# A change to a kernel

A Trainium2 kernel in Tile for eight cores. Each change is traced through the code before it is run; then its result is given, and at the end why.

## The inputs

From the reference program:

~~~python
kernel_name = 'mk_prb_d1_jaxref_r4_43d43f'
_drawn_inputs = setup_float32
def setup_float32(seed: int=0):
    np.random.seed(seed)
    _w = jnp.asarray
    def _L0_attn_setup():
        import jax, jax.numpy as jnp
        import numpy as np
        DIM = 256
        B, S = (4, 1024)
        key = jax.random.key(0)
        ks = jax.random.split(key, 7)
        s = 1.0 / np.sqrt(DIM)
        return {'x': jax.random.normal(ks[0], (B, S, DIM), dtype=jnp.float32), 'wq': jax.random.uniform(ks[1], (DIM, DIM), minval=-s, maxval=s, dtype=jnp.float32), 'bq': jax.random.uniform(ks[2], (DIM,), minval=-s, maxval=s, dtype=jnp.float32), 'wk': jax.random.uniform(ks[3], (DIM, DIM), minval=-s, maxval=s, dtype=jnp.float32), 'bk': jax.random.uniform(ks[4], (DIM,), minval=-s, maxval=s, dtype=jnp.float32), 'wv': jax.random.uniform(ks[5], (DIM, DIM), minval=-s, maxval=s, dtype=jnp.float32), 'bv': jax.random.uniform(ks[6], (DIM,), minval=-s, maxval=s, dtype=jnp.float32)}
    _L0_attn_in = _L0_attn_setup()
    def _L0_ffn_setup():
        import jax, jax.numpy as jnp
        import numpy as np
        ALPHA = 1.0
        key = jax.random.key(0)
        ks = jax.random.split(key, 7)
        B, S, IN, OUT = (8, 2048, 256, 256)
        RANK, DDIM, UDIM = (4, 100, 50)
        return {'hidden_states': jax.random.normal(ks[0], (B, S, IN), dtype=jnp.float32), 'W': jax.random.normal(ks[1], (OUT, IN), dtype=jnp.float32) * 0.02, 'b': jax.random.normal(ks[2], (OUT,), dtype=jnp.float32) * 0.02, 'lora_down': jax.random.normal(ks[3], (RANK, DDIM), dtype=jnp.float32) * 0.1, 'lora_up': jax.random.normal(ks[4], (UDIM, RANK), dtype=jnp.float32) * 0.1, 'down_aux': jax.random.normal(ks[5], (DDIM, IN), dtype=jnp.float32) * 0.03, 'up_aux': jax.random.normal(ks[6], (OUT, UDIM), dtype=jnp.float32) * 0.03}
    _L0_ffn_in = _L0_ffn_setup()
    _d = {'L0_attn_x': _L0_attn_in['x'], 'L0_attn_wq': _L0_attn_in['wq'], 'L0_attn_bq': _L0_attn_in['bq'], 'L0_attn_wk': _L0_attn_in['wk'], 'L0_attn_bk': _L0_attn_in['bk'], 'L0_attn_wv': _L0_attn_in['wv'], 'L0_attn_bv': _L0_attn_in['bv'], 'L0_ffn_W': _L0_ffn_in['W'], 'L0_ffn_b': _L0_ffn_in['b'], 'L0_ffn_lora_down': _L0_ffn_in['lora_down'], 'L0_ffn_lora_up': _L0_ffn_in['lora_up'], 'L0_ffn_down_aux': _L0_ffn_in['down_aux'], 'L0_ffn_up_aux': _L0_ffn_in['up_aux']}
    _x0 = _d['L0_attn_x']
    _d['L0_attn_x'] = jax.random.normal(jax.random.fold_in(jax.random.key(0), 1), (8, 1024, 256), dtype=_x0.dtype)
    del _x0
    return _d
def setup_float32(seed=0):
    import zlib
    import numpy as np
    out = dict(_drawn_inputs(seed))
    spreads = {}
    factors = {'L0_attn_wq': 4.408,
     'L0_attn_bq': 8.0,
     'L0_attn_wk': 4.331,
     'L0_attn_bk': 64.0,
     'L0_ffn_b': 2.923,
     'L0_ffn_lora_down': 2.965,
     'L0_ffn_lora_up': 3.319,
     'L0_ffn_down_aux': 3.093,
     'L0_ffn_up_aux': 3.071,
     'L0_attn_bv': 3.235}
    for name, (base, spread) in spreads.items():
        noise = np.random.default_rng([zlib.crc32(name.encode()), seed]).standard_normal(out[name].shape)
        drawn = base * np.exp(spread * noise) if base else spread * noise
        out[name] = jnp.asarray(drawn.astype(out[name].dtype))
    for name, factor in factors.items():
        out[name] = (out[name] * factor).astype(out[name].dtype)
    return out
def setup_inputs():
    return {k: jnp.asarray(v).astype(jnp.bfloat16) for k, v in setup_float32(0).items()}
~~~

## The kernel

This version passes the check below.

~~~python
import concourse.bass as bass
import concourse.tile as tile
from concourse import mybir
from concourse.libnrt import PhysicalAddress, get_dma_mask_from_physical, logical_to_physical_core_id
from concourse.kernels.custom_comms.mesh import tile_mesh_allgather_device
from concourse.masks import make_identity
BF = mybir.dt.bfloat16
F32 = mybir.dt.float32
ACT = mybir.ActivationFunctionType
ALU = mybir.AluOpType
AX = mybir.AxisListType
ET = mybir.EngineType
NT = 8
D = 256
GROUPS = (
    (0, 2, ((0, 8),)),
    (2, 1, ((0, 8),)),
    (3, 1, ((0, 8),)),
    (4, 1, ((0, 8),)),
    (5, 1, ((0, 8),)),
    (6, 1, ((0, 2), (2, 4), (4, 8))),
    (7, 1, ((0, 2), (2, 4), (4, 8))),
)
PARTS = [(t0, n, lo, hi) for t0, n, ranges in GROUPS for lo, hi in ranges]
ALL_T, COUNTS = len(PARTS), len(PARTS) + 1
CO = D // 8
def input_shard_spec():
    cores = ("core_a", "core_b", "hbm")
    return {
        "L0_attn_x": (cores, None, None),
        "L0_ffn_W": (cores, None),
        "L0_ffn_up_aux": (cores, None),
    }
def _route(arm, src_rank, dst_rank):
    first = arm.logical - arm.logical % 8
    src = logical_to_physical_core_id(first + src_rank, arm.node_id_4, trn_type="TRN2")
    dst = logical_to_physical_core_id(first + dst_rank, arm.node_id_4, trn_type="TRN2")
    pa = PhysicalAddress.from_phys(dst, node_id=arm.node_id_4)
    return pa, get_dma_mask_from_physical(src, dst)
CHUNKS = ((0, 2), (2, 2), (4, 2), (6, 1), (7, 1))
SHIFT = 24.0
FP = 16
INV_LO, INV_HI = 1e-20, 1e25
def kernel(tc, ins, outs):
    nc = tc.nc
    x, out = ins["L0_attn_x"], outs[0]
    with (
        tc.tile_pool(name="const", bufs=1) as cp,
        tc.tile_pool(name="work", bufs=3) as wp,
        tc.tile_pool(name="ps", bufs=8, space=bass.MemoryType.PSUM) as ps,
    ):
        x_sb = cp.tile([128, NT, D], BF, name="x_sb")
        wq = cp.tile([128, 2, D], BF, name="wq")
        wk = cp.tile([128, 2, D], BF, name="wk")
        wv = cp.tile([128, 2, D], BF, name="wv")
        ww = cp.tile([128, D], BF, name="ww")
        bq = cp.tile([128, 2], BF, name="bq")
        lora = cp.tile([128, 2 * 128 + D + CO], BF, name="lora")
        ldT, lu, da, uaT = lora[:, :128], lora[:, 128:256], lora[:, 256 : 256 + D], lora[:, 256 + D :]
        bvb = cp.tile([128, 2, D], BF, name="bvb")
        bb = cp.tile([128, D], F32, name="bb")
        ident = cp.tile([128, 128], BF, name="ident")
        warm = cp.tile([128, 512], BF, name="warm")
        eps = cp.tile([128, 1], F32, name="eps")
        shift = cp.tile([128, 1], F32, name="shift")
        stats = cp.tile([128, NT, 6], F32, name="stats")
        mv = cp.tile([128, NT, 2], F32, name="mv")
        lnv = cp.tile([128, NT], F32, name="lnv")
        rstd = cp.tile([128, NT], F32, name="rstd")
        xn = cp.tile([128, NT, D], BF, name="xn")
        xnT = cp.tile([128, 2, NT * 128], BF, name="xnT")
        A = cp.tile([128, 2, D], BF, name="A")
        cb = cp.tile([128, 2], F32, name="cb")
        GT = cp.tile([128, 2, NT * 128], BF, name="GT")
        lr = cp.tile([128, D + CO], BF, name="lr")
        wvT = cp.tile([128, 2, D], BF, name="wvT")
        myT = cp.tile([128, 2, CO], BF, name="myT")
        allT = cp.tile([128, 8, 2, CO], BF, name="allT")
        V = cp.tile([128, NT, D + 8], BF, name="V")
        R = cp.tile([128, NT, D], F32, name="R")
        PT = [cp.tile([128, NT, n * 128], BF, name=f"PT{c}") for c, (_, n) in enumerate(CHUNKS)]
        rl = cp.tile([128, NT], F32, name="rl")
        ge = cp.tile([128, NT], F32, name="ge")
        good = cp.tile([128, NT], BF, name="good")
        ones = cp.tile([128, FP], BF, name="ones")
        count = cp.tile([FP, 1], F32, name="count")
        counts = cp.tile([FP, 8], F32, name="counts")
        total_good = cp.tile([FP, 1], F32, name="total_good")
        bad = cp.tile([FP, 1], mybir.dt.int32, name="bad")
        recv = [cp.tile([128, hi - lo, n, D], BF, name=f"recv{p}") for p, (_, n, lo, hi) in enumerate(PARTS)]
        own = {t0 + u: (p, u) for p, (t0, n, lo, _) in enumerate(PARTS) if lo == 0 for u in range(n)}
        o_sb = [recv[own[t][0]][:, 0, own[t][1]] for t in range(NT)]
        out_v = out.rearrange("r (p t) d -> p r (t d)", p=128)
        def load(eng, tile, name, pat=None, **kw):
            src = ins[name]
            eng.dma_start(out=tile, in_=src.rearrange(pat, **kw) if pat else src[:, :])
        def stat(t):
            nc.vector.bn_stats(stats[:, t], x_sb[:, t])
        def aggr(t):
            nc.vector.bn_aggr(mv[:, t], stats[:, t])
        def rs(h):
            ts = slice(2 * h, 2 * h + 2)
            nc.scalar.activation(lnv[:, ts], mv[:, ts, 1], ACT.Ln, bias=eps[:])
            yield
            nc.scalar.activation(rstd[:, ts], lnv[:, ts], ACT.Exp, scale=-0.5)
            yield
        def norm(t, eng):
            eng.tensor_scalar(xn[:, t], x_sb[:, t], mv[:, t, 0:1], rstd[:, t : t + 1], ALU.subtract, ALU.mult)
        pts = {}
        def trans(t):
            h, u = divmod(t, 2)
            if u == 0:
                pts[h] = ps.tile([128, 2, 2, 128], BF, name="pt", tag="ps")
            for c in range(2):
                nc.tensor.transpose(pts[h][:, c, u], xn[:, t, c * 128 : (c + 1) * 128], ident[:])
        def evac(h, copy):
            for c in ((0, 1), (1, 2)) if h == 0 else ((0, 2),):
                cs = slice(*c)
                copy(xnT[:, cs, h * 256 : (h + 1) * 256], pts[h][:, cs].rearrange("p c t s -> p c (t s)"))
        def make_a():
            pa = [ps.tile([128, 512], F32, name="pa", tag="ps") for _ in range(2)]
            for i in range(2):
                for oc in range(2):
                    if i + oc == 2:
                        yield
                    nc.tensor.matmul(pa[i][:, :D], wq[:, oc, i * 128 : (i + 1) * 128], wk[:, oc], start=oc == 0, stop=oc == 1)
                nc.scalar.activation(A[:, i], pa[i][:, :D], ACT.Copy, scale=1.0 / 16)
            yield
        def make_cb():
            pcb = ps.tile([128, 512], F32, name="pcb", tag="ps")
            for j in range(2):
                for oc in range(2):
                    nc.tensor.matmul(
                        pcb[:, j : j + 1], wk[:, oc, j * 128 : (j + 1) * 128], bq[:, oc : oc + 1], start=oc == 0, stop=oc == 1
                    )
            nc.scalar.activation(cb[:], pcb[:, :2], ACT.Copy, scale=1.0 / 16)
        def make_wvT():
            pw = ps.tile([128, 2, 2, 128], F32, name="pwv", tag="ps")
            for ic in range(2):
                for oc in range(2):
                    nc.tensor.matmul(pw[:, ic, oc], wv[:, oc, ic * 128 : (ic + 1) * 128], ident[:], start=True, stop=True)
            nc.scalar.copy(wvT[:].rearrange("p c o -> p (c o)"), pw[:].rearrange("p c o i -> p (c o i)"))
        def make_w():
            pl = ps.tile([128, 512], F32, name="pl", tag="ps")
            nc.tensor.matmul(pl[:, :D], ldT, da, start=True, stop=True)
            yield
            nc.tensor.matmul(pl[:, D : D + CO], lu, uaT, start=True, stop=True)
            pw = ps.tile([128, 2, CO], F32, name="pw", tag="ps")
            for ic in range(2):
                nc.tensor.matmul(pw[:, ic], ww[:, ic * 128 : (ic + 1) * 128], ident[:, :CO], start=ic == 0, stop=False, skip_group_check=True)
            yield
            nc.scalar.copy(lr[:], pl[:, : D + CO])
            yield
            for ic in range(2):
                nc.tensor.matmul(pw[:, ic], lr[:, ic * 128 : (ic + 1) * 128], lr[:, D:], start=False, stop=True, skip_group_check=True)
            yield
            nc.vector.tensor_copy(myT[:], pw[:])
            cc.remote_dma_broadcast_einops(
                allT[:].rearrange("p r c o -> p r (c o)"),
                myT[:].rearrange("p c o -> p (c o)"),
                remote_sem=cc.sems[ALL_T],
                repeat="R p f -> S p R f",
            )
            yield
            cc.wait_inc(cc.sems[ALL_T], 16, acquire=[allT[:]])
            yield
        def make_g(c):
            cs = slice(c * 256, (c + 1) * 256)
            pg = [ps.tile([128, 512], F32, name="pg", tag="ps") for _ in range(2 if c < 2 else 1)]
            pj = [pg[0][:, :256], pg[-1][:, 256:]]
            for j, i in ((0, 0), (1, 0), (0, 1), (1, 1)) if c == 0 else ((0, 0), (0, 1), (1, 0), (1, 1)):
                nc.tensor.matmul(pj[j], A[:, i, j * 128 : (j + 1) * 128], xnT[:, i, cs], start=i == 0, stop=i == 1)
            yield
            nc.scalar.activation(GT[:, 0, cs], pj[0], ACT.Identity, bias=cb[:, 0:1])
            yield
            nc.vector.tensor_scalar(GT[:, 1, cs], pj[1], cb[:, 1:2], None, ALU.add)
            yield
        def scores(c, *units):
            t0, n = CHUNKS[c]
            for u in units:
                keys(c, range(u * 4 // n, (u + 1) * 4 // n))
        def keys(c, ks):
            t0, n = CHUNKS[c]
            cs = slice(t0 * 128, (t0 + n) * 128)
            s = ps.tile([128, 4 // n, n * 128], F32, name="s", tag="ps")[:, : len(ks)]
            for k in ks:
                for j in range(2):
                    nc.tensor.matmul(s[:, k - ks[0]], xnT[:, j, k * 128 : (k + 1) * 128], GT[:, j, cs], start=j == 0, stop=j == 1)
            nc.scalar.activation(PT[c][:, ks[0] : ks[-1] + 1], s, ACT.Exp, bias=shift[:])
        def value(h):
            pv = ps.tile([128, 2, D], F32, name="pv", tag="ps")
            for u in range(2):
                t = 2 * h + u
                for i in range(2):
                    nc.tensor.matmul(pv[:, u], xnT[:, i, t * 128 : (t + 1) * 128], wvT[:, i], start=i == 0, stop=i == 1)
            yield
            nc.vector.tensor_add(V[:, 2 * h : 2 * h + 2, :D], pv[:], bb[:].unsqueeze(1).broadcast_to([128, 2, D]))
            yield
        def ffn(t):
            pf = ps.tile([128, 512], F32, name="pf", tag="ps")
            for i in range(2):
                nc.tensor.matmul(pf[:, :D], xnT[:, i, t * 128 : (t + 1) * 128], allT[:, :, i], start=i == 0, stop=i == 1)
            nc.vector.tensor_add(R[:, t], pf[:, :D], x_sb[:, t])
        with (
            tc.manual_schedule(engines={ET.PE, ET.Activation, ET.DVE, ET.Pool, ET.SP}),
            tc.collective(replica_groups=[list(range(8))], shared_outs=[r[:] for r in (*recv, counts, allT)], sems=COUNTS + 1) as cc,
        ):
            def send(arm, dst, src, sem):
                pa, mask = _route(arm, arm.logical % 8, 0)
                cc.remote_dma(
                    dst,
                    src,
                    remote_sem=sem,
                    pid=pa.pnc,
                    routing_id=pa.rid,
                    dma_engine_mask=mask,
                    local_sem=cc.sems[0],
                )
            def send_tile(arm, t, lo=0, hi=D):
                rank = arm.logical % 8
                for p, (t0, n, r0, r1) in enumerate(PARTS):
                    if t0 <= t < t0 + n and r0 <= rank < r1:
                        send(arm, recv[p][:, rank - r0, t - t0, lo:hi], o_sb[t][:, lo:hi], cc.sems[p])
            def attend(t):
                c = max(i for i, (t0, _) in enumerate(CHUNKS) if t0 <= t)
                u = t - CHUNKS[c][0]
                done = [(p, *part) for p, part in enumerate(PARTS) if part[0] + part[1] == t + 1]
                half = D // 2
                steps = ((0, D, 0, NT),)
                if t == NT - 2:
                    steps = ((half, D, 0, NT), (0, half, 0, NT))
                if t == NT - 1:
                    steps = ((half, D, 0, 6), (0, half, 0, 1), (half, D, 6, NT), (0, half, 1, NT))
                pos, ready = {}, []
                for lo, hi, k0, k1 in steps:
                    if k0 == 0:
                        pos[lo] = ps.tile([128, 512], F32, name="po", tag="ps")
                    po, end = pos[lo], hi + (hi == D)
                    for k in range(k0, k1):
                        nc.tensor.matmul(
                            po[:, lo:end], PT[c][:, k, u * 128 : (u + 1) * 128], V[:, k, lo:end], start=k == 0, stop=k == NT - 1
                        )
                    if k1 < NT:
                        continue
                    if hi == D:
                        nc.vector.reciprocal(rl[:, t : t + 1], po[:, D : D + 1])
                    nc.vector.scalar_tensor_tensor(
                        o_sb[t][:, lo:hi], po[:, lo:hi], rl[:, t : t + 1], R[:, t, lo:hi], ALU.mult, ALU.add
                    )
                    ready.append((lo, hi))
                for arm in tc.SwitchCoreId([ET.Pool, ET.SP] if done else [ET.Pool], n=128):
                    rank = arm.logical % 8
                    if rank == 0:
                        if t == 0:
                            cc.wait_entry_barrier(synchronizes=[])
                        for p, t0, n, lo, hi in done:
                            total = sum(_route(arm, r, 0)[1].bit_count() for r in range(max(lo, 1), hi))
                            total *= n * (1 + (len(steps) > 1))
                            cc.wait_inc(cc.sems[p], total, acquire=[recv[p][:]])
                            nc.sync.dma_start(
                                out=out_v[:, lo:hi, t0 * D : (t0 + n) * D], in_=recv[p][:].rearrange("p r t d -> p r (t d)")
                            )
                    else:
                        for lo, hi in ready:
                            send_tile(arm, t, lo, hi)
            nc.scalar.preload_act_table_set("natural_log_exp_and_others")
            xr = x.rearrange("b (p t) d -> p (b t) d", p=128)
            def load_x(lo):
                nc.sync.dma_start(out=x_sb[:, lo : lo + 2], in_=xr[:, lo : lo + 2])
            nc.vector.memset(warm[:], 0.0)
            nc.vector.memset(lora[:], 0.0)
            make_identity(nc, ident[:])
            nc.gpsimd.memset(ww[CO:64], 0.0)
            nc.gpsimd.memset(ww[64:128], 0.0)
            nc.gpsimd.memset(V[:, :, D : D + 1], 1.0)
            load(nc.gpsimd, lu[:50, :4], "L0_ffn_lora_up")
            load(nc.gpsimd, uaT[:50], "L0_ffn_up_aux", "o u -> u o")
            load_x(0), load_x(2)
            load(nc.sync, wq[:], "L0_attn_wq", "(c p) i -> p c i", p=128)
            load(nc.sync, wk[:], "L0_attn_wk", "(c p) i -> p c i", p=128)
            load_x(4), load_x(6)
            load(nc.sync, wv[:], "L0_attn_wv", "(c p) i -> p c i", p=128)
            load(nc.sync, bq[:], "L0_attn_bq", "(c p) -> p c", p=128)
            nc.sync.dma_start(out=bvb[:, 0], in_=ins["L0_attn_bv"][:].unsqueeze(0).broadcast_to([128, D]))
            nc.sync.dma_start(out=bvb[:, 1], in_=ins["L0_ffn_b"][:].unsqueeze(0).broadcast_to([128, D]))
            load(nc.sync, da[:100], "L0_ffn_down_aux")
            load(nc.sync, ww[:CO], "L0_ffn_W")
            load(nc.sync, ldT[:100, :4], "L0_ffn_lora_down", "r d -> d r")
            nc.gpsimd.memset(ones[:], 1.0)
            nc.vector.memset(eps[:], 1e-5)
            nc.vector.memset(shift[:], -SHIFT)
            dummy = ps.tile([128, 512], F32, name="dummy", tag="ps")
            for _ in range(8):
                nc.tensor.matmul(dummy[:], warm[:, :128], warm[:], start=True, stop=True)
            r0, r1, r2, r3 = map(rs, range(4))
            g0, g1, g2, g3 = map(make_g, range(4))
            v0, v1, v2, v3 = map(value, range(4))
            we = make_w()
            stat(0), stat(1), aggr(0), aggr(1)
            next(r0), next(r0)
            stat(2), stat(3), aggr(2), aggr(3)
            next(r1), next(r1)
            ma = make_a()
            next(ma)
            norm(0, nc.vector), norm(1, nc.vector)
            trans(0), trans(1)
            next(ma)
            stat(4)
            make_cb()
            norm(2, nc.vector)
            aggr(4)
            evac(0, nc.vector.tensor_copy)
            norm(3, nc.vector)
            make_wvT()
            trans(2)
            next(g0)
            trans(3)
            stat(5)
            next(g0), next(g0)
            aggr(5)
            evac(1, nc.vector.tensor_copy)
            next(r2)
            next(v0)
            stat(6), stat(7)
            next(r2)
            scores(0, 0)
            next(g1)
            aggr(6), norm(4, nc.vector), aggr(7), norm(5, nc.vector)
            next(g1), next(g1)
            next(r3), next(r3)
            scores(0, 1)
            next(v1)
            trans(4), trans(5)
            nc.gpsimd.tensor_add(bb[:], bvb[:, 0], bvb[:, 1])
            norm(6, nc.vector), norm(7, nc.vector)
            evac(2, nc.vector.tensor_copy)
            scores(1, 0, 1)
            next(v0)
            trans(6), trans(7)
            evac(3, nc.vector.tensor_copy)
            next(we), next(we), next(we)
            scores(0, 2)
            next(v2)
            next(we)
            next(we)
            next(we)
            next(v1)
            next(v2)
            scores(0, 3)
            next(g2), next(g2), next(g2)
            scores(1, 2)
            next(v3), next(v3)
            scores(1, 3)
            ffn(0)
            attend(0)
            ffn(1)
            attend(1)
            scores(2, 0)
            ffn(2)
            attend(2)
            scores(2, 1)
            next(g3), next(g3), next(g3)
            ffn(3)
            attend(3)
            scores(2, 2, 3)
            ffn(4)
            attend(4)
            ffn(5)
            attend(5)
            scores(3, 0, 1)
            ffn(6)
            scores(4, 0)
            keys(4, range(4, 6))
            attend(6)
            keys(4, range(6, 8))
            ffn(7)
            attend(7)
            nc.vector.tensor_scalar(ge[:], rl[:], INV_LO, None, ALU.is_ge)
            nc.vector.scalar_tensor_tensor(good[:], rl[:], INV_HI, ge[:], ALU.is_le, ALU.mult)
            pg = ps.tile([128, 512], F32, name="pgood", tag="ps")
            nc.tensor.matmul(pg[:FP, :NT], ones[:], good[:], start=True, stop=True)
            nc.vector.tensor_reduce(count[:], pg[:FP, :NT], AX.X, ALU.add)
            cc.remote_dma_broadcast_einops(
                counts[:].unsqueeze(2), count[:], remote_sem=cc.sems[COUNTS], repeat="R p f -> S p R f"
            )
            cc.wait_inc(cc.sems[COUNTS], 16, acquire=[counts[:]])
            for arm in tc.SwitchCoreId([ET.Pool], n=128):
                rank = arm.logical % 8
                if rank:
                    sent = (NT + 2) * _route(arm, rank, 0)[1].bit_count()
                    cc.wait_inc(cc.sems[0], sent, acquire_for_writing=[recv[p][:] for p in sorted({p for p, _ in own.values()})], block_collective=True)
            nc.vector.tensor_reduce(total_good[:], counts[:], AX.X, ALU.add)
            nc.vector.tensor_scalar(bad[:], total_good[:], 8 * NT * 128 - 0.5, None, ALU.is_lt)
        verdict = nc.values_load(bad[0:1, 0:1], min_val=0, max_val=1)
        with tc.If(verdict > 0):
            o_all = cp.tile([128, NT, D], BF, name="o_all")
            every = cp.tile([128, 8, NT * D], BF, name="every")
            for t in range(NT):
                qs = slice(t * 128, (t + 1) * 128)
                ss = [ps.tile([128, 512], F32, name="se", tag="ps") for _ in range(2)]
                mx = wp.tile([128, 2], F32, name="mx")
                nm = wp.tile([128, 1], F32, name="nm")
                for n in range(2):
                    for j in range(2):
                        nc.tensor.matmul(ss[n][:], GT[:, j, qs], xnT[:, j, n * 512 : (n + 1) * 512], start=j == 0, stop=j == 1)
                    nc.vector.tensor_reduce(mx[:, n : n + 1], ss[n][:], AX.X, ALU.max)
                nc.vector.tensor_reduce(nm[:], mx[:], AX.X, ALU.max, negate=True)
                P = wp.tile([128, 1024], BF, name="P")
                l = wp.tile([128, 2], F32, name="l")
                for n in range(2):
                    nc.scalar.activation(P[:, n * 512 : (n + 1) * 512], ss[n][:], ACT.Exp, bias=nm[:], accum_out=l[:, n : n + 1])
                pt = ps.tile([128, 8, 128], BF, name="pte", tag="ps")
                for k in range(NT):
                    nc.tensor.transpose(pt[:, k], P[:, k * 128 : (k + 1) * 128], ident[:])
                PTe = wp.tile([128, 8, 128], BF, name="PTe")
                nc.vector.tensor_copy(PTe[:], pt[:])
                po = ps.tile([128, 512], F32, name="poe", tag="ps")
                for k in range(NT):
                    nc.tensor.matmul(po[:, :D], PTe[:, k], V[:, k, :D], start=k == 0, stop=k == NT - 1)
                ri = wp.tile([128, 1], F32, name="ri")
                nc.vector.tensor_reduce(ri[:], l[:], AX.X, ALU.add)
                nc.vector.reciprocal(ri[:], ri[:])
                nc.vector.scalar_tensor_tensor(o_all[:, t], po[:, :D], ri[:], R[:, t], ALU.mult, ALU.add)
            tile_mesh_allgather_device(
                tc, every[:], o_all[:].rearrange("p t d -> p (t d)"), "R p f -> S p R f", replica_groups=[list(range(8))]
            )
            nc.sync.dma_start(out=out.rearrange("r (p t) d -> p r (t d)", p=128), in_=every[:])
~~~

## The check

Each version is built for the chip and then run in the instruction-level simulator with its race detector on. The run must end, and the outputs must be finite and agree with the reference within bounds. A version can fail by a data race, a semaphore race, a deadlock, NaN or inf, wrong values, a read of memory that it has not written, or a refusal by the build. The simulator fills memory that was never written with NaN and refuses most reads of bytes that still belong to an earlier tile. Tile gives a tile its slot at its first write; tiles of one tag take their slots in the order in which the code first writes them, while other ready work may be reordered; a deadlock over slots is found when the kernel is built. The race detector takes semaphore waits and drains, with what follows from them, as order. Queue order serves between TensorE's matmuls and transposes, except in the row-tile case below; on another engine it does not order a compute instruction's write after an earlier compute instruction's read, whatever the distance. It also counts as data races, when nothing orders them, two engines on one PSUM bank and 32-partition quadrant, reads included; two matmuls from different row tiles of one tiling mode into one bank and quadrant; and two Pool instructions in which different Q7 cores both read or both write the same 16 partitions, the cores being counted from each operand's start partition. A wait on an engine's compute instruction covers its earlier compute instructions. Most reads of SBUF or PSUM bytes last written under another tensor's name are refused, padding included.

## Change 1, to the kernel above

~~~diff
--- before.py
+++ after.py
@@ -230,7 +230,7 @@
                 if t == NT - 2:
                     steps = ((half, D, 0, NT), (0, half, 0, NT))
                 if t == NT - 1:
-                    steps = ((half, D, 0, 6), (0, half, 0, 1), (half, D, 6, NT), (0, half, 1, NT))
+                    steps = ((192, D, 0, 6), (96, 192, 0, 4), (192, D, 6, NT), (96, 192, 4, NT), (0, 96, 0, NT))
                 pos, ready = {}, []
                 for lo, hi, k0, k1 in steps:
                     if k0 == 0:
@@ -255,7 +255,7 @@
                             cc.wait_entry_barrier(synchronizes=[])
                         for p, t0, n, lo, hi in done:
                             total = sum(_route(arm, r, 0)[1].bit_count() for r in range(max(lo, 1), hi))
-                            total *= n * (1 + (len(steps) > 1))
+                            total *= n * len(ready)
                             cc.wait_inc(cc.sems[p], total, acquire=[recv[p][:]])
                             nc.sync.dma_start(
                                 out=out_v[:, lo:hi, t0 * D : (t0 + n) * D], in_=recv[p][:].rearrange("p r t d -> p r (t d)")
~~~

### Trace

1. Hunk 1 replaces the `steps` of `attend(7)`: four entries over two column ranges become five over three, (192,256), (96,192) and (0,96). It touches the `po` tiles of tag "ps", `o_sb[7]`, `rl`, the matmuls on `PT[4]` and `V`, and the list `ready`. Hunk 2 replaces `n * (1 + (len(steps) > 1))` by `n * len(ready)` in the amount rank 0 waits for on `cc.sems[p]`.

2. Hunk 1, loop by hand, with D = 256 and NT = 8.
 - Entry 1 (192, D, 0, 6): `k0 == 0`, so `pos[192]` is created; `end` is 257; k = 0..5; k1 < 8, so `continue`.
 - Entry 2 (96,192,0,4): `pos[96]` is created; k = 0..3; `continue`.
 - Entry 3 (192,D,6,8): uses `pos[192]`, k = 6, 7, with stop at 7; then the reciprocal of column 256 goes into `rl[:, 7:8]`, and columns 192..255 are written.
 - Entry 4 (96,192,4,8): completes `pos[96]`.
 - Entry 5 (0,96,0,8): creates `pos[0]` and completes it.

 Each range sees k = 0..7 exactly once, with start only at 0. The union 0..96..192..256 covers the tile without overlap.

3. Does an open group lose its partial sum when another begins? Groups 192 and 96 are interleaved, and the start of one clears bits over its whole bank. Each `pos[lo]` is its own `ps.tile`, and PSUM tiles are padded to a bank, so the banks differ. The Trainium skill's PSUM page limits the clearing to the bank containing the output, so neither group touches the other.

4. Does a DVE read meet a TensorE write in one bank? The reads of `pos[192]` come after entry 3, while entries 4 and 5 write other banks. Each tile is read only after its stop matmul, by a tracked dependency. `rl` is written at entry 3, before entries 4 and 5 use it. That answers the collision question: none.

5. Slots: tag "ps" has 8 bufs and `attend(7)` now takes three instead of two. At entry 2 both open tiles need only two slots. The third is first written after entry 4's matmuls. Older tiles (`s`, `pf`, tile 6's `po`) are released by ACT or DVE work already issued earlier, none of which waits for `attend(7)`. `pgood` comes afterwards. No cycle shows.

6. Legality: the float32 PSUM reads start at byte offsets 0, 384 and 768; the bf16 `o_sb` writes start at 0, 192 and 384. All are aligned to the element. The furthest output ends at column 257 of 512. The remote sends carry 64 or 96 columns, and `send_tile` slices both sides with the same `lo:hi`. These are legal shapes.

7. Hunk 2: `ready` has one entry for t = 0..5, two for t = 6 and three for t = 7.
 - Part 0 (t0 = 0, n = 2) is done at t = 1: factor 2·1, and each sender sent tiles 0 and 1 once, so 2.
 - Tile 6: factor 2, two sends.
 - Tile 7: factor 3, three sends from each rank in `range(max(lo,1), hi)`.

 Rank 0's amounts equal what arrives on `cc.sems[p]`, for the ranges (0,2), (2,4) and (4,8) alike.

8. Each `send` also carries `local_sem=cc.sems[0]`. Who waits for that on a sender? `sent = (NT + 2) * _route(arm, rank, 0)[1].bit_count()`, and this line is outside the diff. Let b be the mask's bit count. Before: tiles 0..5 give 6 sends, tile 6 gives 2, tile 7 gives 2; total 10 = NT + 2, which agrees. After: 6 + 2 + 3 = 11 sends, so 11b increments, while the wait still asks for 10b.

9. Can anything make the ten counted sends the first ten? The eleven are issued from Pool before the wait, in the arms of `attend`. The Trainium skill's DMA page says completion is not in issue order across the engines, and that when transfers in flight share one semaphore, a count can be reached by a later transfer's early increments. So 10b can be met while b increments of any of the last sends, tile 7's three pieces or tile 6's, are still outstanding. No line waits for the remaining b. The wait therefore has different increments that can meet it, and b increments are ordered with no wait.

10. What does the short wait guard? `acquire_for_writing` on the own `recv` tiles, with `block_collective=True`. No printed line after it writes those tiles: the fallback writes `o_all` and `every`. So no memory write follows in print that would show a data race first. The missing count is too low, not too high, so the wait ends and no hang follows from it. Rank 0 skips this arm, and its amounts were right in step 7, so the values are likely to be right too.

11. Weighing: the matmul splitting, banks, slots and rank 0's counts hold. The one fault is the unchanged `NT + 2` against eleven local increments on ranks 1 to 7. It is present on every schedule, and the forecast is that the race detector reports it as a semaphore race on `cc.sems[0]`.

Verdict before the run: it fails with a semaphore race (chance of passing: 4 in 100).

### Result

The version was refused by the build.

~~~text
ValueError: the descriptor rings are reset (REBASE) at I-2666 in basic block tile_context_88_test_kernel_if_I-2350_true while send I-1783 (kernel.py:242) may still read them: it counts on its own local_sem, and GpSimd has not waited for that count on every path. Bacc also resets ahead of the first send in or after a branch or loop that sends. Wait on GpSimd ahead of the reset (wait_inc(..., block_collective=True), or nc.gpsimd.wait_ge in a critical section), outside any branch or loop that the send is not in, and hold that order with tc.add_manual_dep. If a hand-written loop waits at its top, wait once more behind it. A wait in a tc.For_i counts if constant bounds give the loop a trip. dma_reset does not wait for sends
~~~

## Trying a fix

Step 8 found it: `attend(7)` now sends three pieces, so ranks 1 to 7 issue 11 sends, while `sent` still counts `NT + 2`, which is 10. The build refuses this itself: GpSimd has not waited for the full `local_sem` count of send I-1783 before the rings are reset at I-2666, inside the fallback branch. The count has to become 11, `NT + 3`.

~~~diff
--- before.py
+++ after.py
@@ -388,5 +388,5 @@
                 rank = arm.logical % 8
                 if rank:
-                    sent = (NT + 2) * _route(arm, rank, 0)[1].bit_count()
+                    sent = (NT + 3) * _route(arm, rank, 0)[1].bit_count()
                     cc.wait_inc(cc.sems[0], sent, acquire_for_writing=[recv[p][:] for p in sorted({p for p, _ in own.values()})], block_collective=True)
             nc.vector.tensor_reduce(total_good[:], counts[:], AX.X, ALU.add)
~~~

Six single sends, two for tile 6 and three for tile 7 make 11, so the blocking Pool wait covers every send before the fallback's reset. Rank 0's amounts on `cc.sems[p]` already use `len(ready)` and match. What remains is a second fault hidden behind the refusal, such as the simulator objecting to a count or to the interleaved groups; the banks and slots traced clean, so a pass is likely. Chance of passing: 88 in 100.

The patched version passed the check.

The run confirms that with `NT + 3` the build accepts the kernel and the check passes; the patched version was not run on a chip. The patch cures the fault and keeps the five-entry `steps`. It adds no wait: the existing Pool wait now covers all 11b increments. The constant still has to be kept in step with `steps` by hand; the length of `ready`, summed over the tiles, would follow by itself.

## Why change 1 failed

The rule comes from the message: GpSimd must have waited for a send's full `local_sem` count, on every path, before the descriptor rings are reset. By default `cc.wait_inc` only declares a count; `block_collective=True` makes this one a Pool wait, but its amount was b short, b being the mask's bit count. Before the change, two pieces for tile 7 made exactly the 10 sends that `NT + 2` counts, which protected the reset.

On a chip. The build refuses this version, so no program exists and nothing reaches a chip.

The trace in hindsight. Steps 8 and 9 reached the true fault: 11b sent, 10b awaited. Step 10 stopped short. It asked what the wait guards, quoted both `acquire_for_writing` and `block_collective=True`, and followed up only the first. It drew nothing from `block_collective=True`, which makes this a wait that Pool executes and that holds this collective's later sends, signals and waits. It named the fallback only for its writes to `o_all` and `every`, without asking what `tile_mesh_allgather_device` needs on Pool. That a later collective follows inside `tc.If(verdict > 0)` is printed; that a ring reset there is checked at build time is told only by the message.

Step 11 then assumed that the race detector would meet the shortfall, so a build check was never weighed and a semaphore race was forecast in place of a refusal by the build. Step 10's "the wait ends and no hang follows" was not run. The counts in steps 2 and 7 and the slots in step 5 stand, and the patched version keeps those lines.

To carry over. When a change alters the number of sends that carry a `local_sem`, recount every wait on that semaphore, including a constant outside the diff, and ask what collective work after a `block_collective=True` wait depends on it. A count left short can be refused at build time, before any race is looked for.
